# Two transformer layers: latent attention, routed experts, causal attention, chosen experts

A Trainium2 kernel in Tile, and a series of changes to it. Each change is traced through the code, then its result is given.

`two_layers` keeps all 2048 rows of `x` in SBUF and runs two attention layers, each followed by expert layers. Python generators hold the work: `beside` moves a main generator and a list of side generators one step per round, and that fixes the code order. In the second layer `heads` splits queries and keys into three bf16 parts, stores them to `parts_d`, and `fetch` loads them as nine products into one of three `qkp` pairs. Pass i of the last loop traces `maxima(i)` beside `attend(i - 1)`, while `fetch(i + 1)`, `choose` and `finish` run as side generators. Manual schedules keep the engines they name in program order, and the framework derives every wait from the tile accesses in code order.

## The inputs

The reference program's inputs, by name, type and shape:

~~~text
L0_attn_h_t: float32 [2, 1024, 128]
L0_attn_W_DQ: float32 [128, 32]
L0_attn_b_DQ: float32 [32]
L0_attn_W_UQ: float32 [32, 1024]
L0_attn_b_UQ: float32 [1024]
L0_attn_W_DKV: float32 [128, 32]
L0_attn_b_DKV: float32 [32]
L0_attn_W_UK: float32 [32, 1024]
L0_attn_b_UK: float32 [1024]
L0_attn_W_UV: float32 [32, 1024]
L0_attn_b_UV: float32 [1024]
L0_attn_W_QR: float32 [32, 256]
L0_attn_b_QR: float32 [256]
L0_attn_W_KR: float32 [128, 32]
L0_attn_b_KR: float32 [32]
L0_attn_W_O: float32 [1024, 128]
L0_attn_b_O: float32 [128]
L0_ffn_gate_w: float32 [8, 128]
L0_ffn_expert_gate: float32 [8, 352, 128]
L0_ffn_expert_up: float32 [8, 352, 128]
L0_ffn_expert_down: float32 [8, 128, 352]
L0_ffn_shared_gate: float32 [352, 128]
L0_ffn_shared_up: float32 [352, 128]
L0_ffn_shared_down: float32 [128, 352]
L1_attn_w_qkv: float32 [128, 384]
L1_attn_w_out: float32 [128, 128]
L1_ffn_Wr: float32 [128, 8]
L1_ffn_br: float32 [8]
L1_ffn_W1: float32 [8, 128, 128]
L1_ffn_b1: float32 [8, 128]
L1_ffn_W2: float32 [8, 128, 128]
L1_ffn_b2: float32 [8, 128]
~~~

## The kernel

This version passes the check below. Parts that the changes do not touch are left out, as marked.

~~~python
import math
from contextlib import ExitStack
from itertools import chain, islice, zip_longest
import ml_dtypes
import numpy as np
import concourse.bass as bass
import concourse.tile as tile
from concourse import mybir
from concourse.masks import make_identity
from concourse._compat import with_exitstack
F32 = mybir.dt.float32
BF16 = mybir.dt.bfloat16
I32 = mybir.dt.int32
AF = mybir.ActivationFunctionType
ALU = mybir.AluOpType
AX = mybir.AxisListType
PSUM = bass.MemoryType.PSUM
P = 128
B, S, D = 2, 1024, 128
NT = S // P
NTT = B * NT
NE = 8
LN_EPS = 1e-5
H0, DC, DR = 8, 32, 32
DA = DC + 1
QSCALE = 1.0 / math.sqrt(128 + DR)
FF = 352
FCH = ((0, 128), (128, 128), (256, 96))
WE = 2 * FF + 3 * D
NBLK = (2 * S + NE * (P - 1)) // P
H1, DH, NG = 16, 8, 4
SCALE1 = DH ** -0.5
MASKED = -(2.0 ** 100)
IN_ORDER = {mybir.EngineType.PE, mybir.EngineType.DVE, mybir.EngineType.Pool}
IN_ORDER.add(mybir.EngineType.SP)
ALL_IN_ORDER = IN_ORDER | {mybir.EngineType.Activation}
XB = 12
KP = 9 * DH
@with_exitstack
def two_layers(ctx: ExitStack, tc: tile.TileContext, a: dict, out: bass.AP):
    nc = tc.nc
    const = ctx.enter_context(tc.tile_pool(name="const", bufs=1))
    xt_pool = ctx.enter_context(tc.tile_pool(name="xt", bufs=2))
    small = ctx.enter_context(tc.tile_pool(name="small", bufs=3))
    ffn = ExitStack()
    w_ffn = ffn.enter_context(tc.tile_pool(name="w_ffn", bufs=1, side="right"))
    rt = ffn.enter_context(tc.tile_pool(name="rt", bufs=1, side="right"))
    x = const.tile([P, NTT, D], F32, name="x")
# ... lines 49 to 53 left out
    ident = const.tile([P, P], F32, name="ident")
    make_identity(nc, ident)
    identb = const.tile([P, P], BF16, name="identb")
    make_identity(nc, identb)
    mask_st = const.tile([P, P], BF16, name="mask_st")
# ... lines 59 to 63 left out
    mask_ts = const.tile([P, P], BF16, name="mask_ts")
# ... lines 65 to 69 left out
    mhalf = const.tile([P, NT], F32, name="mhalf")
    nc.gpsimd.memset(mhalf, -0.5)
    rev_i = const.tile([P, NE], I32, name="rev_i")
    nc.gpsimd.iota(rev_i, pattern=[[-1, NE]], base=NE, channel_multiplier=0)
    rev = const.tile([P, NE], F32, name="rev")
    nc.vector.tensor_copy(rev, rev_i)
    end_i = const.tile([P, 1], I32, name="end_i")
    nc.gpsimd.iota(end_i, pattern=[[0, 1]], base=NE * P, channel_multiplier=1)
    row_end = const.tile([P, 1], F32, name="row_end")
    nc.vector.tensor_copy(row_end, end_i)
    def load(name, shape, src):
        t = const.tile(shape, F32, name=name)
        nc.scalar.dma_start(t, src)
        return t
# ... lines 84 to 88 left out
    def layernorm_steps(b, bank, xt, keep=None, halves=(0, 1), fine=False, pool=False):
        stats = small.tile([P, NT, 6], F32, name="stats")
        mv = small.tile([P, NT, 2], F32, name="mv")
        rows = [4 * half + i for half in halves for i in range(4)]
        for n in rows:
            nc.vector.bn_stats(stats[:, n, :], x[:, b * NT + n, :])
            nc.vector.bn_aggr(mv[:, n, :], stats[:, n, :])
            if fine and n % 2:
                yield
        rstd = small.tile([P, len(rows)], F32, name="rstd")
        inverse = rsqrt_pool if pool else rsqrt_steps
        for _ in inverse(mv[:, rows[0] : rows[-1] + 1, 1], rstd, len(rows)):
            if fine:
                yield
        xns = []
        for m, n in enumerate(rows):
            if keep is None:
                xn = small.tile([P, D], F32, name="xn", bufs=4)
            else:
                xn = keep[:, n, 0:D]
            nc.vector.tensor_scalar(
                xn, x[:, b * NT + n, :], mv[:, n, 0:1], rstd[:, m : m + 1],
                ALU.subtract, ALU.mult,
            )
            xns.append(xn)
            if fine and n % 2:
                yield
        yield
        for h in range(len(halves)):
            tp = bank()
            for i in range(4):
                nc.tensor.transpose(tp[:, i * P : (i + 1) * P], xns[4 * h + i], ident)
            nc.scalar.copy(xt[:, h * 512 : (h + 1) * 512], tp)
            if fine:
                yield
        yield
    def rsqrt_steps(v, rstd, n):
        var = small.tile([P, n], F32, name="var")
        nc.vector.tensor_scalar(var, v, LN_EPS, None, ALU.add)
        half = small.tile([P, n], I32, name="vhalf")
# ... lines 129 to 132 left out
        fix = small.tile([P, n], F32, name="fix")
# ... lines 134 to 138 left out
    def rsqrt_pool(v, rstd, n):
        var = small.tile([P, n], F32, name="var")
        nc.gpsimd.tensor_scalar(var, v, LN_EPS, None, ALU.add)
        nc.gpsimd.tensor_tensor(rstd, var, mhalf[:, 0:n], ALU.pow)
        fix = small.tile([P, n], F32, name="fix")
# ... lines 144 to 147 left out
        for _ in range(2):
            yield
    def spread(steps, n):
        for _ in steps:
            for _ in range(n):
                yield
    def top2_steps(s, n, low, found):
        for k in range(2):
            top = small.tile([P, n], F32, name=f"top{k}")
            nc.vector.tensor_reduce(top, s, AX.X, ALU.max)
            hot = small.tile([P, n, NE], F32, name=f"hot{k}")
# ... lines 159 to 162 left out
            at = small.tile([P, n], F32, name=f"at{k}")
# ... lines 164 to 168 left out
            if k == 0:
                yield
                rest = small.tile([P, n, NE], F32, name="rest")
                nc.vector.scalar_tensor_tensor(rest, hot, low, s, ALU.mult, ALU.add)
                s = rest
    def top2(s, n, low):
        found = []
        for _ in top2_steps(s, n, low, found):
            pass
        return found
    def after(n, steps, every=1):
        for _ in range(n):
            yield
        yield from spread(steps, every)
    def hurry(steps, n):
        for k, _ in enumerate(steps):
            if k % n == n - 1:
                yield
    def once(f, *args):
        f(*args)
        yield
    def beside(main, extras, ends=False):
        for _ in main:
            extras = [e for e in extras if next(e, e) is not e]
        while ends and extras:
            extras = [e for e in extras if next(e, e) is not e]
        return extras
    wall = w_ffn.tile([P, NE + 1, WE], F32, name="wall")
# ... lines 197 to 199 left out
    u_pool = quot.enter_context(tc.tile_pool(name="u", bufs=2))
    w_vo = u_pool.tile([P, 2, D], F32, name="w_vo", bufs=1)
    late = []
    tri = rt.tile([P, P], BF16, name="tri")
# ... lines 204 to 208 left out
    onesq = rt.tile([P, P], BF16, name="onesq")
    nc.vector.memset(onesq, 1.0)
    before = rt.tile([P, NE, NE], F32, name="before")
# ... lines 212 to 216 left out
    def counted(name, shape, pattern, by_partition=0):
        t = rt.tile(shape, F32, name=name)
        i = rt.tile([P, P], I32, name="counted")
# ... lines 220 to 229 left out
    PAD = 4
    cums = [rt.tile([P, PAD + NT, NE], BF16, name=f"cum{i}") for i in range(4)]
# ... lines 232 to 234 left out
    def route(b, bank, spare):
        xn = spare().rearrange("p (n d) -> p n d", d=D)
        xt = xt_pool.tile([P, S], F32, name="xt")
# ... lines 238 to 246 left out
        top = small.tile([P, NT], F32, name="lmax")
        nc.vector.tensor_reduce(top, lg, AX.X, ALU.max)
        pr = rt.tile([P, NT, NE], F32, name="probs", bufs=2)
# ... lines 250 to 254 left out
        tot = small.tile([P, NT], F32, name="tot")
        nc.vector.tensor_reduce(tot, pr, AX.X, ALU.add)
        nc.vector.reciprocal(tot, tot)
        nc.vector.tensor_mul(pr, pr, tot.unsqueeze(2).to_broadcast(bc))
        yield
        found = []
# ... lines 261 to 271 left out
        yield
        yield
# ... lines 274 to 282 left out
        t8 = rt.tile([P, NE, NT], F32, name="t8", bufs=2)
        nc.vector.tensor_tensor(
            t8, rk[:, NT].unsqueeze(2).to_broadcast([P, NE, NT]), thr, ALU.is_gt
        )
        nb = rt.tile([P, NE], F32, name="nblk", bufs=2)
# ... lines 288 to 292 left out
        first = rt.tile([P, NE], F32, name="fblk", bufs=2)
        nc.vector.tensor_reduce(first, t8, AX.X, ALU.add)
        at = rt.tile([P, NT, NE], F32, name="place", bufs=2)
# ... lines 296 to 300 left out
        pf = rt.tile([P, 2, NT], F32, name="posf", bufs=2)
# ... lines 302 to 304 left out
        pos = const.tile([P, 2, NT], I32, name=f"pos{b}")
# ... lines 306 to 310 left out
        v = rt.tile([P, 2, NT], F32, name="v", bufs=2)
# ... lines 312 to 315 left out
        for k, (by, op) in enumerate(((P - 1, ALU.bitwise_and), (7, ALU.logical_shift_right))):
            ti = rt.tile([P, 2, NT], I32, name=f"part{k}")
            nc.vector.tensor_scalar(ti, pos, by, None, op)
            tf = rt.tile([P, 2, NT], F32, name=f"partf{k}")
# ... lines 320 to 322 left out
        rb = rt.tile([P, 2 * NT, 2, NBLK], F32, name="rb")
        def flat2(t):
            return t.rearrange("p k n -> p (k n)")
# ... lines 326 to 337 left out
        of = rt.tile([P, 2, NBLK], F32, name="of", bufs=2)
# ... lines 339 to 363 left out
        row = rt.tile([P, NBLK], I32, name=f"row{b}")
# ... lines 365 to 369 left out
        gone = rt.tile(bc, F32, name="gone")
# ... lines 371 to 373 left out
        ef = rt.tile([P, NBLK], F32, name="ef", bufs=2)
        nc.vector.tensor_reduce(ef, gone, AX.X, ALU.add)
        nc.vector.tensor_scalar(ef, ef, float(NE - 1), float(WE), ALU.min, ALU.mult)
        base = rt.tile([P, NBLK], I32, name=f"base{b}")
# ... lines 378 to 380 left out
    xb_pool = ffn.enter_context(tc.tile_pool(name="xb", bufs=XB, side="right"))
    xbs, turns = {}, set()
    def get(b):
        row = routed[b][3]
        for j in range(NBLK):
            while j >= XB and (b, (j - XB) // 4) not in turns:
                yield
            xb = xb_pool.tile([P, D], F32, name="xb")
            nc.gpsimd.indirect_dma_start(
                out=xb, out_offset=None, in_=xn_d[b],
                in_offset=bass.IndirectOffsetOnAxis(ap=row[:, j : j + 1], axis=0),
                bounds_check=S - 1, oob_is_err=True,
            )
            xbs[b, j] = xb
            yield
    with ExitStack() as att:
        ps = att.enter_context(tc.tile_pool(name="ps", bufs=3, space=PSUM))
        pn = att.enter_context(tc.tile_pool(name="pn", bufs=1, space=PSUM))
        pu = att.enter_context(tc.tile_pool(name="pu", bufs=1, space=PSUM))
        wa = att.enter_context(tc.tile_pool(name="wa", bufs=1))
        lat = att.enter_context(tc.tile_pool(name="lat", bufs=2))
        q_pool = att.enter_context(tc.tile_pool(name="q", bufs=6))
        e0_pool = att.enter_context(tc.tile_pool(name="e0", bufs=10))
        s_pool = att.enter_context(tc.tile_pool(name="s", bufs=4))
        def bank0():
            return ps.tile([P, 512], F32, tag="ps", name="bank0")
        def spare0():
            t = e0_pool.tile([P, 2, 512], F32, tag="ex0", name="spare")
            return t.rearrange("p a b -> p (a b)")
        quot_bank = [lambda: pn.tile([P, 512], F32, tag="pn", name="y")]
        w_up = q_pool.tile([P, 3, H0, DA], F32, tag="q2", name="w_up")
        nc.scalar.dma_start(w_up, a["w_up"])
        w_o = q_pool.tile([P, H0, D], F32, tag="q2", name="w_o")
        nc.scalar.dma_start(w_o, a["w_o"].rearrange("(h d) e -> d h e", d=P))
        g = wa.tile([DA, H0, DC + DR], F32, name="g")
# ... lines 416 to 427 left out
        gc = wa.tile([DA, H0], F32, name="gc")
        gp = ps.tile([P, H0, DA], F32, tag="ps", name="gp")
# ... lines 430 to 435 left out
        vo = ps.tile([P, 2, D], F32, tag="ps", name="vo")
# ... lines 437 to 444 left out
        bv = q_pool.tile([P, H0, P], F32, tag="q2", name="bv")
        nc.vector.tensor_copy(bv, w_up[:, 2, :, DC : DC + 1].to_broadcast([P, H0, P]))
        bo = ps.tile([P, D], F32, tag="ps", name="bo")
# ... lines 448 to 451 left out
        b_all = wa.tile([P, D], F32, name="b_all")
        nc.vector.tensor_tensor(b_all, bo, b_o, ALU.add)
        onesb = wa.tile([P, P], BF16, name="onesb")
        nc.vector.memset(onesb, 1.0)
        ones32 = wa.tile([P, DC], F32, name="ones32")
        nc.vector.memset(ones32, 1.0)
        mps = [wa.tile([P, 4, 4, 64], BF16, name=f"mp{i}") for i in range(2)]
        for t in mps:
            nc.gpsimd.memset(t, 0.0)
        mrs = [wa.tile([P, 2, S], BF16, name=f"mr{i}") for i in range(2)]
        ctx_b, qs, last_rows = {}, {}, {}
        def prepare(b):
            xt = xt_pool.tile([P, S], F32, name="xt")
            xn = e0_pool.tile([P, NT, D], F32, tag="ex0", name="xn0")
            yield from layernorm_steps(b, bank0, xt, xn)
            cq = lat.tile([DA, S], F32, name="cq")
            nc.gpsimd.memset(cq[DC:DA, :], 1.0)
            key2 = lat.tile([P, S], F32, name="key2")
            pq = ps.tile([P, S], F32, tag="ps", name="pcq")
            pk = ps.tile([P, S], F32, tag="ps", name="pk")
# ... lines 472 to 484 left out
            val = lat.tile([P, NT, DC], F32, name="val")
            pv = ps.tile([P, NT, DC], F32, tag="ps", name="pv")
# ... lines 487 to 494 left out
            cc = lat.tile([P, H0, NT], F32, name="cc")
            pc = ps.tile([P, NT, H0], F32, tag="ps", name="pc")
# ... lines 497 to 507 left out
        def queries(i):
            b, hg = divmod(i, 2)
            cq = ctx_b[b][0]
            qs[i] = []
            for pr in range(2):
                pq = ps.tile([P, S], F32, tag="ps", name="pq")
                h = 4 * hg + 2 * pr
                for c in range(2):
                    cols = slice(512 * c, 512 * (c + 1))
                    nc.tensor.matmul(
                        pq[:, cols], g[:, h : h + 2, :], cq[:, cols], start=True, stop=True
                    )
                q2 = q_pool.tile([P, S], F32, tag="q2", name="q2")
                nc.scalar.activation(q2, pq, AF.Copy, scale=QSCALE)
                qs[i].append(q2)
                yield
        def maxima0(i):
            b, hg = divmod(i, 2)
            _, key2, _, cc = ctx_b[b]
            mx2 = small.tile([P, 4, NT, 2], F32, name="mx2a", bufs=2)
            rows = None
            for st in range(NT):
                for c in range(2):
                    for pr in range(2):
                        sc = ps.tile([P, 2, 512], F32, tag="ps", name="sc")
# ... lines 533 to 546 left out
                if st % 4 == 3:
                    half = st // 4
                    sts = slice(4 * half, 4 * half + 4)
                    m4 = small.tile([P, 4, 4], F32, name="m4", bufs=2)
# ... lines 551 to 557 left out
                    for k in range(3):
                        nc.vector.tensor_copy(mp[:, :, :, k], m4)
                        if k < 2:
                            r = small.tile([P, 4, 4], F32, name=f"mq{k}", bufs=2)
                            nc.vector.tensor_tensor(r, m4, mp[:, :, :, k], ALU.subtract)
                            m4 = r
                    def rows(half=half, mp=mp):
                        pm = ps.tile([P, 2, 512], F32, tag="ps", name="pm")
# ... lines 566 to 576 left out
        def attend0(i):
# ... lines 578 to 580 left out
            def run():
                if late:
                    late.pop(0)()
            adder = nc.vector if i == 2 * B - 1 else nc.gpsimd
            for c in range(2):
# ... lines 586 to 588 left out
                for k in range(NT):
                    es = []
                    for pr in range(2):
                        sc = ps.tile([P, 2, 512], F32, tag="ps", name="sc")
# ... lines 593 to 604 left out
                        ex = e0_pool.tile([P, 2, 512], F32, name="ex0")
                        nc.scalar.activation(ex, sc, AF.Exp)
                        es.append(ex)
                        if k == 1:
                            t = s_pool.tile([P, 2, 512], F32, name="sum")
# ... lines 610 to 619 left out
                    if ud is None:
                        ud = pu.tile([P, 512], F32, tag="pu", name="ud")
# ... lines 622 to 631 left out
                def end(c=c, ud=ud, sums=sums, es=es, values=values):
                    values()
                    us = u_pool.tile([P, 2, 512], F32, name="us", bufs=1)
                    nc.scalar.copy(us[:, 0, :], ud)
                    den = pn.tile([P, 512], F32, tag="pn", name="den")
# ... lines 637 to 643 left out
                    ot = u_pool.tile([P, 512], F32, name="ot0", bufs=1)
                    def divide(n):
                        cs = slice(n * P, (n + 1) * P)
                        rden = u_pool.tile([P, P], F32, name="rden")
                        nc.vector.reciprocal(rden, us[:, 1, cs])
                        nc.vector.tensor_tensor(ot[:, cs], us[:, 0, cs], rden, ALU.mult)
# ... lines 650 to 663 left out
                    late.append(add)
                late.append(end)
            if i == 2 * B - 1:
                run()
# ... lines 668 to 672 left out
        for i in range(n + 1):
# ... lines 674 to 678 left out
            if i == n:
                ahead = chain(hurry(route(0, bank0, spare0), 2), get(0))
            def more():
                if i == 1:
                    yield from prepare(1)
                if i + 1 < n:
                    yield from queries(i + 1)
            passes.append(spread(more(), 4))
            if i < n:
                with tc.manual_schedule(engines={mybir.EngineType.PE}):
                    for _ in zip_longest(*passes):
                        pass
            else:
                with tc.manual_schedule(engines=IN_ORDER):
                    for _ in zip_longest(*passes):
                        next(ahead, None)
    ma = ctx.enter_context(tc.tile_pool(name="ma", bufs=2, space=PSUM, reuse_waits="tile"))
    sa = ctx.enter_context(tc.tile_pool(name="sa", bufs=3, space=PSUM, reuse_waits="tile"))
    pu1 = ctx.enter_context(tc.tile_pool(name="pu1", bufs=1, space=PSUM, reuse_waits="tile"))
    def banks():
        return ma.tile([P, 2, 512], F32, tag="ma", name="banks")
    def bank1():
        return sa.tile([P, 512], F32, tag="sa", name="bank1")
    hid = ffn.enter_context(tc.tile_pool(name="hid", bufs=2, side="right", reuse_waits="tile"))
    sgp = ffn.enter_context(tc.tile_pool(name="sg", bufs=2, side="right", reuse_waits="tile"))
    blk = ffn.enter_context(tc.tile_pool(name="blk", bufs=2, side="right", reuse_waits="tile"))
    hds = [blk.tile([P, 3 * D], F32, name=f"hds{i}", bufs=1) for i in range(3)]
    for t in hds:
        nc.gpsimd.memset(t[:, FF:], 0.0)
    def shared(b):
        xt = routed[b][0]
        for gi in range(2):
            cols = slice(512 * gi, 512 * (gi + 1))
            n0 = b * NT + 4 * gi
            hd = hid.tile([P, 3, 512], F32, name="hd")
            for c, (f0, fn) in enumerate(FCH):
                gu = ma.tile([P, 2, 512], F32, tag="ma", name="gu")
                for s in range(2):
                    nc.tensor.matmul(
                        gu[:fn, s, :], wall[:, 0, FF * s + f0 : FF * s + f0 + fn],
                        xt[:, cols], start=True, stop=True,
                    )
                sl = sgp.tile([P, 512], F32, name="sl")
                nc.scalar.activation(sl[:fn], gu[:fn, 0, :], AF.Silu)
                nc.vector.tensor_mul(hd[:fn, c, :], sl[:fn], gu[:fn, 1, :])
                yield
            yield
            acc = bank1().rearrange("p (n d) -> p n d", d=D)
            for i in range(4):
                for c, (f0, fn) in enumerate(FCH):
                    c0 = 2 * FF + D * c
                    nc.tensor.matmul(
                        acc[:, i, :], hd[:fn, c, i * P : (i + 1) * P],
                        wall[:fn, 0, c0 : c0 + D], start=(c == 0), stop=(c == 2),
                    )
            nc.vector.tensor_add(x[:, n0 : n0 + 4, :], acc, x[:, n0 : n0 + 4, :])
    flat = wall.rearrange("p e w -> p (e w)")
    def blocks(b):
# ... lines 737 to 740 left out
        def turn(gi):
            j, m = groups[gi]
            tp = bank1()
            for i in range(m):
                nc.tensor.transpose(tp[:, i * P : (i + 1) * P], xbs[b, j + i], ident)
            xbt = blk.tile([P, 4 * P], F32, name="xbt")
            nc.scalar.copy(xbt[:, : m * P], tp[:, : m * P])
            xbts[gi] = xbt
            turns.add((b, gi))
        def up(j):
            e0 = nc.values_load(
                base[0:1, j : j + 1], engines=[mybir.EngineType.PE],
                min_val=WE, max_val=NE * WE,
                skip_runtime_bounds_check_because="a minimum bounds the expert",
            )
            e0s[j] = e0
            gu = ma.tile([P, 2, 512], F32, tag="ma", name="gub")
            for s in range(2):
                nc.tensor.matmul(
                    gu[:, s, 0:FF], xbts[j // 4][:, (j % 4) * P : (j % 4 + 1) * P],
                    flat[:, bass.ds(e0 + FF * s, FF)], start=True, stop=True,
                )
            sl = sgp.tile([P, FF], F32, name="slb")
            nc.scalar.activation(sl, gu[:, 0, 0:FF], AF.Silu)
            nc.vector.tensor_mul(hds[j % 3][:, 0:FF], sl, gu[:, 1, 0:FF])
        hts = {}
        def mid(j):
            ht = bank1()[:, 0 : 3 * P].rearrange("p (c n) -> p c n", n=P)
            for c in range(3):
                nc.tensor.transpose(
                    ht[:, c, :], hds[j % 3][:, c * P : (c + 1) * P], ident
                )
            h = blk.tile([P, 3, P], F32, name="hts")
            nc.scalar.copy(h, ht)
            hts[j] = h
        ybs = {}
        def down(j):
            gi = j // 4
            if gi not in ybs:
                ybs[gi] = blk.tile([P, 4, D], F32, name="yb")
            y = pu1.tile([P, D], F32, tag="pu1", name="yblk")
            for c, (f0, fn) in enumerate(FCH):
                nc.tensor.matmul(
                    y, hts[j][:fn, c, :],
                    flat[:fn, bass.ds(e0s[j] + (2 * FF + D * c), D)],
                    start=(c == 0), stop=(c == 2),
                )
            nc.vector.tensor_scalar(
                ybs[gi][:, j % 4, :], y, weight[:, j : j + 1], None, ALU.mult
            )
            j0, m = groups[gi]
            if j == j0 + m - 1:
                nc.sync.dma_start(back[:, j0 : j0 + m], ybs[gi][:, :m])
        turn(0)
        for j in range(NBLK + 2):
            if j < NBLK:
                if j % 4 == 2 and j // 4 + 1 < len(groups):
                    turn(j // 4 + 1)
                up(j)
            if 0 <= j - 1 < NBLK:
                mid(j - 1)
            if 0 <= j - 2:
                down(j - 2)
            yield
    def combine(b, half):
        pos = routed[b][1]
        for k in range(2):
            for n in range(4 * half, 4 * half + 4):
                nc.gpsimd.indirect_dma_start(
                    out=x[:, b * NT + n, :], out_offset=None, in_=ys_d[b],
                    in_offset=bass.IndirectOffsetOnAxis(ap=pos[:, k, n : n + 1], axis=0),
                    bounds_check=NBLK * P - 1, oob_is_err=True, compute_op=ALU.add,
                )
                yield
    def quotients():
        quot_bank[0] = bank1
        while late:
            late.pop(0)()
            if len(late) % 2 == 0:
                yield
    def spare1():
        return hid.tile([P, 3, 512], F32, tag="hd", name="spare")[:, 0:2].rearrange("p a b -> p (a b)")
    def experts():
        yield from blocks(0)
        passed.append("blocks")
        yield from shared(0)
        passed.append("shared")
        yield from shared(1)
        yield from blocks(1)
    passed = []
    def rows1():
        yield from hurry(route(1, bank1, spare1), 3)
        rows = get(1)
        while "blocks" not in passed:
            next(rows, None)
            yield
        for _ in range(2):
            next(rows, None)
            yield
        for half in range(2):
            for n, _ in enumerate(combine(0, half)):
                if n % 2:
                    next(rows, None)
                yield
            passed.append(half)
        yield from rows
    main = experts()
    extras = [ahead, quotients(), after(3, rows1())]
    with tc.manual_schedule(engines=ALL_IN_ORDER):
        extras = beside(islice(main, 8), extras)
    quot.close()
    early = ctx.enter_context(tc.tile_pool(name="early", bufs=1, reuse_waits="tile"))
    rope = ctx.enter_context(tc.tile_pool(name="rope", bufs=2, reuse_waits="tile"))
    qkp = [
        [early.tile([P, 4, S], BF16, name=f"{n}p{i}") for n in ("q", "k")] for i in range(3)
    ]
    WH, HV = 32, DH + 1
    vps = [early.tile([P, NT, H1 * HV + WH], F32, name=f"vp{b}") for b in range(B)]
    for t in vps:
        nc.gpsimd.memset(t, 1.0)
    ct = early.tile([P, S], F32, name="ct")
    nc.scalar.dma_start(ct, a["cos_t"])
    st_ = early.tile([P, S], F32, name="st")
    nc.scalar.dma_start(st_, a["sin_t"])
    ones1 = early.tile([1, P], F32, name="ones1")
# ... lines 866 to 868 left out
    def heads(b, half, xt):
        cols = slice(512 * half, 512 * (half + 1))
        yield from layernorm_steps(b, bank1, xt[:, cols], None, (half,), True, b == 1)
        if half == 0:
            first = early.tile([P, P], F32, name=f"first{b}")
            nc.vector.tensor_copy(first, xt[:, 0:1].to_broadcast([P, P]))
            firsts[b] = first
        def turned(i):
            ta = rope.tile([P, 512], F32, name="ta")
            tb = rope.tile([P, 512], F32, name="tb")
            pab = banks()
            for k, w in enumerate((w_qkv, w_rot)):
                nc.tensor.matmul(
                    pab[:, k, :], w[:, D * i : D * (i + 1)], xt[:, cols],
                    start=True, stop=True,
                )
            yield
            nc.vector.tensor_tensor(ta, pab[:, 0, :], ct[:, cols], ALU.mult)
            nc.vector.tensor_tensor(tb, pab[:, 1, :], st_[:, cols], ALU.mult)
            eng, lag = (nc.gpsimd, 2) if b else (nc.vector, 1)
            eng.tensor_tensor(ta, ta, tb, ALU.add)
            for k in range(3):
                for _ in range(lag):
                    yield
                h = rope.tile([P, 512], BF16, name=f"qk{k}")
                nc.scalar.copy(h, ta)
                nc.sync.dma_start(parts_d[b][i, k, :, cols], h)
                if b == 0 and half == 1:
                    due.append(fetch(0, [(k, i)]))
                if k < 2:
                    yield
                    eng.tensor_tensor(ta, ta, h, ALU.subtract)
            yield
        due = []
        for _ in zip_longest(turned(0), chain([0], turned(1))):
            yield
            while len(due) > 2:
                next(due.pop(0))
        for f in due:
            yield
            next(f)
        if half:
            pv = banks().rearrange("p a (n d) -> p (a n) d", d=D)
            for n in range(NT):
                nc.tensor.matmul(
                    pv[:, n, :], xt[:, n * P : (n + 1) * P], w_qkv[:, 2 * D : 3 * D],
                    start=True, stop=True,
                )
            nc.scalar.copy(
                vps[b][:, :, 0 : H1 * HV].rearrange("p n (h d) -> p n h d", d=HV)[:, :, :, 0:DH],
                pv.rearrange("p n (h d) -> p n h d", d=DH),
            )
            yield
    def wait_for(what, steps):
        while what not in passed:
            yield
        yield from steps
    def fetch(i, whats=None):
        b, gr = divmod(i, NG)
        rows = slice(4 * DH * gr, 4 * DH * (gr + 1))
        for k, what in whats or [(k, what) for k in range(3) for what in range(2)]:
            for n in range(3):
                pair = 3 * k + n if what == 0 else 3 * n + k
                nc.sync.dma_start(
                    qkp[i % 3][what][DH * pair : DH * (pair + 1)].rearrange("d j s -> d (j s)"),
                    parts_d[b][what, k, rows, :].rearrange("(d j) s -> d (j s)", j=4),
                )
            yield
    def halves(i):
        return (1, 0) if i < B * NG - 1 else (0, 1)
    def maxima(i):
        qp, kp = qkp[i % 3]
        mx = small.tile([P, 4, NT], F32, name="mx")
        mx2 = small.tile([P, 4, NT // 2, 2], F32, name="mx2")
# ... lines 943 to 963 left out
        def send(half, mp):
            tp = sa.tile([48, P], BF16, tag="sa", name="tp_m")
            nc.tensor.transpose(tp, mp.rearrange("p k j n -> p (k j n)"), identb)
            mt = small.tile([48, P], BF16, name="mt")
            nc.vector.tensor_copy(mt, tp)
            md = tc.dram_tile([48, P], BF16, name=f"md{i}_{half}")
            nc.sync.dma_start(md, mt)
            nc.sync.dma_start(
                qp[KP : KP + 3, :, 512 * half : 512 * (half + 1)].rearrange(
                    "k j (n s) -> k j n s", s=P
                ),
                md.rearrange("(k j n) s -> k j n s", k=3, j=4),
            )
        def take():
            if ready and ready[0][0] == 0:
                ready.pop()[1]()
            elif ready:
                ready[0][0] -= 1
        for half in halves(i):
            for st in range(4 * half + 3, 4 * half - 1, -1):
                for c in range(half + 1):
                    w = min(st * P + P - 512 * c, 512)
                    for heads in ((0, 1, 2, 3),) if w <= 256 else ((0, 1), (2, 3)):
                        tile_of(st, c, heads)
                        take()
# ... lines 989 to 993 left out
            mp = small.tile([P, 3, 4, 4], BF16, name="mp")
            rest = m4
            for k in range(3):
                if k < 2:
                    nc.gpsimd.tensor_copy(mp[:, k], rest)
                    r = small.tile([P, 4, 4], F32, name=f"mr{k}") if k == 0 else mp[:, 2]
                    nc.gpsimd.tensor_tensor(r, rest, mp[:, k], ALU.subtract)
                    rest = r
            ready.append([1, lambda half=half, mp=mp: send(half, mp)])
            yield
        late.append(ready.pop()[1])
    def both_heads(b, xt):
        halves = [heads(b, half, xt) for half in range(2)]
        ready = [2 * b + half for half in range(2)]
        return [wait_for(n, after(6 if b == 0 else 3, h)) for n, h in zip(ready, halves)]
    def heads0():
        xt = xt_pool.tile([P, S], F32, name="xt")
        for _ in hurry(zip_longest(*both_heads(0, xt)), 2):
            yield
        yield
        passed.append("fetched")
        yield from after(4, fetch(1))
    def results1():
        for half in range(2):
            yield from spread(combine(1, half), 2)
            passed.append(2 + half)
    def heads1():
        xt = xt_pool.tile([P, S], F32, name="xt")
        for _ in zip_longest(*both_heads(1, xt)):
            yield
    late = []
    first_maxima = wait_for("fetched", maxima(0))
    with tc.manual_schedule(engines=ALL_IN_ORDER):
        for _, kp in qkp:
            nc.sync.dma_start(kp[KP : KP + 3].rearrange("k j s -> k (j s)"), a["ones"])
        extras += [heads0(), first_maxima]
        extras = beside(main, extras)
        extras += [results1(), heads1()]
        while first_maxima in extras:
            extras = beside(islice([0], 1), extras)
    ffn.close()
    u1_pool = ctx.enter_context(tc.tile_pool(name="u1", bufs=6, reuse_waits="tile"))
    e_pool = ctx.enter_context(tc.tile_pool(name="e", bufs=17, reuse_waits="tile"))
    o_pool = ctx.enter_context(tc.tile_pool(name="o", bufs=2, reuse_waits="tile"))
    f_pool = ctx.enter_context(tc.tile_pool(name="f", bufs=2, reuse_waits="tile"))
    us = {}
    def attend(i):
        b, gr = divmod(i, NG)
        qp, kp = qkp[i % 3]
        us[i] = u1_pool.tile([P, S], F32, name="u1")
        up = None
        steps = [(c, k) for c in halves(i) for k in range(4 * c + 4)]
        for n, (c, k) in enumerate(steps):
            t0 = k * P
            c0, lo, hi = 512 * c, max(512 * c, t0), 512 * c + 512
            w = hi - lo
            m = 1 if w > 256 else 2
            es = []
            for j0 in range(0, 4, m):
                sc = bank1().rearrange("p (m w) -> p m w", m=m)
                for j in range(m):
                    nc.tensor.matmul(
                        sc[:, j, 0:w], kp[0 : KP + 3, j0 + j, t0 : t0 + P],
                        qp[0 : KP + 3, j0 + j, lo:hi], start=True, stop=True,
                    )
                ex = e_pool.tile([P, 512], F32, name="ex").rearrange("p (m w) -> p m w", m=m)
                nc.scalar.activation(ex[:, :, 0:w], sc[:, :, 0:w], AF.Exp, scale=SCALE1)
                if lo == t0:
                    on = ex[:, :, 0:P]
                    nc.gpsimd.affine_select(
                        out=on, in_=on, compare_op=ALU.is_ge, fill=0.0, base=0,
                        pattern=[[0, m], [1, P]], channel_multiplier=-1,
                    )
                es += [ex[:, j, 0:w] for j in range(m)]
                if m == 1 and j0 == 1:
                    yield
            if n % 2 == 0:
                flush()
            if k == 0:
                up = pu1.tile([P, 512], F32, tag="pu1", name="up")
            def values(c=c, k=k, lo=lo, c0=c0, es=es, up=up, end=(t0 + P == hi)):
                for j in range(4):
                    h = HV * (4 * gr + j)
                    nc.tensor.matmul(
                        up[WH * j : WH * (j + 1), lo - c0 :],
                        vps[b][:, k, h : h + WH], es[j],
                        start=(k == 0), stop=end,
                    )
                if end:
                    nc.scalar.copy(us[i][:, 512 * c : 512 * (c + 1)], up)
            late.append(values)
            yield
    def flush():
        for f in late:
            f()
        late.clear()
    chosen = {}
    def choose(b):
        pv = bank1()
        nc.tensor.matmul(
            pv[:, 0:P], w_qkv[:, 2 * D : 3 * D], firsts[b], start=True, stop=True
        )
        v0 = f_pool.tile([P, P], F32, name="v0")
        nc.vector.tensor_copy(v0, pv[:, 0:P])
        yield
        pr = bank1()
        nc.tensor.matmul(pr[:, 0:D], v0, w_out1, start=True, stop=False)
        nc.tensor.matmul(pr[:, 0:D], ones1, x[0:1, b * NT, :], start=False, stop=True)
        r0 = f_pool.tile([P, D], F32, name="r0")
        nc.vector.tensor_copy(r0, pr[:, 0:D])
        stats = f_pool.tile([P, 6], F32, name="rstats")
        mv = f_pool.tile([P, 2], F32, name="rmv")
        nc.vector.bn_stats(stats, r0)
        nc.vector.bn_aggr(mv, stats)
        rstd = f_pool.tile([P, 1], F32, name="rrstd")
        yield from rsqrt_pool(mv[:, 1:2], rstd, 1)
        nc.vector.tensor_scalar(r0, r0, mv[:, 0:1], rstd, ALU.subtract, ALU.mult)
        yield
        yield
        pt = bank1()
        nc.tensor.transpose(pt[:, 0:P], r0, ident)
        rt0 = f_pool.tile([P, P], F32, name="rt0")
        nc.vector.tensor_copy(rt0, pt[:, 0:P])
        yield
        rt = bank1()
        nc.tensor.matmul(rt[:, :NE], rt0, w_r, start=True, stop=True)
        rs = small.tile([P, 1, NE], F32, name="rs")
        nc.vector.tensor_tensor(rs[:, 0, :], rt[:, :NE], b_r, ALU.add)
        w1, w2, b1, b2 = [], [], [], []
        for k, (_, _, at) in enumerate(top2(rs, 1, -3.0e38)):
            row = f_pool.tile([P, 1], I32, name=f"row{k}")
            nc.vector.tensor_scalar(row, at, float(-P), row_end, ALU.mult, ALU.add)
            ex = f_pool.tile([P, 1], I32, name=f"exp{k}")
            nc.vector.tensor_scalar(ex, at, -1.0, float(NE), ALU.mult, ALU.add)
            for kept, name, src, idx, width, last in (
                (w1, "w1", "w1", row, D, NE * D - 1), (b1, "b1", "b1", row, 1, NE * D - 1),
                (w2, "w2", "w2", row, D, NE * D - 1), (b2, "b2", "b2", ex, D, NE - 1),
            ):
                t = f_pool.tile([P, width], F32, name=f"{name}_{k}")
                nc.gpsimd.indirect_dma_start(
                    out=t, out_offset=None, in_=a[src],
                    in_offset=bass.IndirectOffsetOnAxis(ap=idx, axis=0),
                    bounds_check=last, oob_is_err=True,
                )
                kept.append(t)
                yield
        yield
        bsum = f_pool.tile([P, D], F32, name="bsum")
        nc.gpsimd.tensor_tensor(bsum, b2[0], b2[1], ALU.add)
        nc.gpsimd.tensor_scalar(bsum, bsum, 0.5, None, ALU.mult)
        chosen[b] = (w1, w2, b1, bsum)
        yield
    def finish(b, half):
        ot = o_pool.tile([P, 512], F32, name="ot")
        for i in range(4):
            s0 = (4 * half + i) * P
            tp = bank1().rearrange("p (h d) -> p h d", d=WH)
            for gr in range(NG):
                nc.tensor.transpose(
                    tp[:, 4 * gr : 4 * gr + 4, :], us[NG * b + gr][:, s0 : s0 + P], ident
                )
            yield
            rden = small.tile([P, H1], F32, name="rden")
            nc.vector.reciprocal(rden, tp[:, :, DH])
            o = o_pool.tile([P, H1 * DH], F32, name="o")
            nc.vector.tensor_tensor(
                o.rearrange("p (h d) -> p h d", d=DH), tp[:, :, 0:DH],
                rden.unsqueeze(2).to_broadcast([P, H1, DH]), ALU.mult,
            )
            yield
            po = bank1()
            nc.tensor.transpose(po[:, 0:P], o, ident)
            nc.scalar.copy(ot[:, i * P : (i + 1) * P], po[:, 0:P])
            yield
        py = bank1().rearrange("p (n d) -> p n d", d=D)
        for i in range(4):
            nc.tensor.matmul(
                py[:, i, :], ot[:, i * P : (i + 1) * P], w_out1, start=True, stop=True
            )
        n0 = b * NT + 4 * half
        nc.vector.tensor_add(x[:, n0 : n0 + 4, :], py, x[:, n0 : n0 + 4, :])
        yield
        xt = o_pool.tile([P, 512], F32, name="xth")
        yield from layernorm_steps(b, bank1, xt, None, (half,), True, True)
        w1, w2, b1, bsum = chosen[b]
        nc.vector.tensor_tensor(
            x[:, n0 : n0 + 4, :], x[:, n0 : n0 + 4, :],
            bsum.unsqueeze(1).to_broadcast([P, 4, D]), ALU.add,
        )
        hs = []
        for k in range(2):
            ph = bank1()
            nc.tensor.matmul(ph, w1[k], xt, start=True, stop=True)
            hk = f_pool.tile([P, 512], F32, name=f"h{k}", bufs=1)
            nc.scalar.activation(hk, ph, AF.Gelu, bias=b1[k])
            hs.append(hk)
            yield
        py = bank1().rearrange("p (n d) -> p n d", d=D)
        for i in range(4):
            for k in range(2):
                nc.tensor.matmul(
                    py[:, i, :], hs[k][:, i * P : (i + 1) * P], w2[k],
                    start=(k == 0), stop=(k == 1),
                )
        res = f_pool.tile([P, 4, D], F32, name="res")
        nc.vector.scalar_tensor_tensor(
            res, py, 0.5, x[:, n0 : n0 + 4, :], ALU.mult, ALU.add
        )
        nc.sync.dma_start(
            out[n0 * P : (n0 + 4) * P, :].rearrange("(n p) d -> p n d", p=P), res
        )
        yield
    n = B * NG
    for i in range(1, n + 1):
        passes = []
        if i < n:
            passes.append(maxima(i))
        passes.append(attend(i - 1))
        if i + 1 < n:
            extras.append(after(1, fetch(i + 1)))
        b, gr = divmod(i, NG)
        if gr == 1:
            extras.append(after(4, choose(b), 3))
        if gr == 0:
            first, other = halves(i - 1)
            extras.append(after(18 if first else 9, finish(b - 1, first)))
            extras.append(after(30, finish(b - 1, other)))
        with tc.manual_schedule(engines=ALL_IN_ORDER if i < 4 else IN_ORDER):
            extras = beside(zip_longest(*passes), extras)
            if i == n:
                flush()
                extras = beside((), extras, True)
def kernel(**inputs):
    import numpy as np
    import concourse.bacc as bacc
    from concourse.bass_utils import run_bass_kernel_spmd
    i = {k: np.asarray(v) for k, v in inputs.items()}
    def l0(k):
        return i["L0_attn_" + k]
    def with_bias(w):
        return np.concatenate([l0("W_" + w), l0("b_" + w)[None]], axis=0)
    def ffn(w):
        return np.concatenate([i["L0_ffn_shared_" + w][None], i["L0_ffn_expert_" + w]], axis=0)
    def by_column(w):
        return w.reshape(-1, w.shape[1] // (4 * DH), 4, DH).swapaxes(2, 3).reshape(w.shape)
# ... lines 1239 to 1242 left out
    arrays = {
# ... lines 1244 to 1268 left out
        "cos_t": by_column(np.tile(np.cos(freqs), (1, 2 * H1))).T,
        "sin_t": by_column(
            np.tile(np.concatenate([-np.sin(freqs), np.sin(freqs)], axis=1), (1, H1))
# ... lines 1272 to 1282 left out
    args = {
        k[3:-5]: nc.dram_tensor(k, v.shape, mybir.dt.from_np(v.dtype), kind="ExternalInput").ap()
        for k, v in arrays.items()
    }
    out = nc.dram_tensor("out_0_dram", (B * S, D), F32, kind="ExternalOutput").ap()
# ... lines 1288 to 1292 left out
~~~

## The check

Each version is built for the chip and then run in the instruction-level simulator with its race detector on. The run must end, and the outputs must be finite and agree with the reference within bounds. A version can fail by a data race (a PSUM bank conflict among them), a semaphore race, a deadlock, NaN or inf, wrong values, a read of memory that it has not written, or a refusal by the build. The simulator fills memory that was never written with NaN and refuses most reads of bytes that still belong to an earlier tile. Tile gives a tile its slot at its first write; tiles of one tag take their slots in the order in which the code first writes them, while other ready work may be reordered; a deadlock over slots is found when the kernel is built.

## Change 1, to the kernel above

~~~diff
--- before.py
+++ after.py
@@ -902,7 +902,7 @@
         due = []
         for _ in zip_longest(turned(0), chain([0], turned(1))):
             yield
-            while len(due) > 2:
+            while len(due) > 1:
                 next(due.pop(0))
         for f in due:
             yield
~~~

The change makes `heads` issue each queued `fetch(0, [(k, i)])` as soon as more than one is waiting in `due`, where before it took more than two. Two things are to be checked: whether each such `fetch` reads `parts_d[0]` only after the stores of both halves of that part, and whether the in-order SP queue never waits in a `fetch` for work that needs a later SP store.

In half 1, `fetch(0, [(k, i)])` enters `due` right behind `nc.sync.dma_start(parts_d[b][i, k, :, cols], h)`. Half 0 runs the same steps, is released by mark 0 ahead of mark 1, and stands first in `zip_longest`, so its store of the same part is already traced. With `lag` 1, `turned(0)` stores in calls 3, 5 and 7, and `turned(1)` in calls 4, 6 and 8. At `> 1` the first fetch comes after call 4, behind both stores it reads. Queue order alone does not land a store (the Trainium skill, "DMA: Bandwidth & Descriptors"), but a read of stores traced before it gets a wait on their completion.

On SP each fetch therefore waits for stores in front of it and, where it is the first to write a tile of `qkp[0]`, for tiles of closed pools that held the space. The stores wait for `nc.scalar.copy(h, ta)` and vector work, and all of this is traced earlier. The rows of `qkp[0]` that it writes have had no reader. Five fetches leave in the loop and one in `for f in due:`, so all six precede `passed.append("fetched")`, which releases `maxima(0)`.

Verdict: it passes the check.

Result: the version passed the check.

## Change 2, to the kernel above

~~~diff
--- before.py
+++ after.py
@@ -1152,7 +1152,6 @@
                 nc.tensor.transpose(
                     tp[:, 4 * gr : 4 * gr + 4, :], us[NG * b + gr][:, s0 : s0 + P], ident
                 )
-            yield
             rden = small.tile([P, H1], F32, name="rden")
             nc.vector.reciprocal(rden, tp[:, :, DH])
             o = o_pool.tile([P, H1 * DH], F32, name="o")
@@ -1174,7 +1173,9 @@
         nc.vector.tensor_add(x[:, n0 : n0 + 4, :], py, x[:, n0 : n0 + 4, :])
         yield
         xt = o_pool.tile([P, 512], F32, name="xth")
-        yield from layernorm_steps(b, bank1, xt, None, (half,), True, True)
+        for m, _ in enumerate(layernorm_steps(b, bank1, xt, None, (half,))):
+            for _ in range(5 - 4 * m):
+                yield
         w1, w2, b1, bsum = chosen[b]
         nc.vector.tensor_tensor(
             x[:, n0 : n0 + 4, :], x[:, n0 : n0 + 4, :],
@@ -1210,7 +1211,7 @@
             passes.append(maxima(i))
         passes.append(attend(i - 1))
         if i + 1 < n:
-            extras.append(after(1, fetch(i + 1)))
+            extras.append(after(3, once(fetch, i + 1, nc.sync)))
         b, gr = divmod(i, NG)
         if gr == 1:
             extras.append(after(4, choose(b), 3))
~~~

The change drops a yield in `finish`, runs its `layernorm_steps` coarsely with the vector-engine inverse root, and queues the later loads as `once(fetch, i + 1, nc.sync)`. Two things are to be checked: whether the four `xn` slots are released without a circular wait when two `finish` generators interleave, and whether `qkp[(i + 1) % 3]` is loaded before `maxima(i + 1)` and `attend(i + 1)` read it.

The tag `xn` has `bufs=4`. A coarse `layernorm_steps` writes four `xn` tiles, yields, and transposes them when resumed. `range(5 - 4 * m)` puts five rounds between the two. The `finish` generators of batch 0 start after 18 and 30 rounds, those of batch 1 after 9 and 30, so they are 12 or 21 rounds apart. The first one's transposes are traced before the second one writes, and the slots close no circle.

`fetch` contains `yield`, so `f(*args)` in `once` only builds a generator, which nothing advances. No `dma_start` of its body is issued. `nc.sync` would also bind to `whats`, a second fault, but the body that would use it is never entered.

`heads` and `heads0` still advance `fetch(0)` and `fetch(1)`. `fetch(2)`, queued at i = 1, was the first to fill `qkp[2]`. That pair now gets only rows 72 to 74, from `a["ones"]` and `send`. At i = 2 `maxima(2)` takes `qkp[2]`, and `attend(2)` wants `qp[0 : KP + 3, j0 + j, lo:hi]`: 72 of 75 rows have no writer, and their bytes are not this tile's.

Verdict: it reads memory that it has not written, or goes out of bounds.

Result: the version read memory that it had not written, or went out of bounds.

~~~text
RuntimeError: Attempt to read data for sbuf tensor qp2_3271 (id: 398) accessed memory that's potentially conflicting with
  - key2_314 (line 469, id: 65)
~~~

## Change 3, to the kernel above

This one passes the check and is taken as given; some later changes start from it.

~~~diff
--- before.py
+++ after.py
@@ -269,8 +269,8 @@
             nc.vector.tensor_tensor(
                 cums[i + 1][:, PAD:], cums[i][:, PAD:], cums[i][:, PAD - m : PAD + NT - m], ALU.add
             )
-        yield
-        yield
+        for _ in range(4):
+            yield
         rk = bank()[:, 0 : (NT + 1) * NE].rearrange("p (n e) -> p n e", e=NE)
         nc.tensor.matmul(rk[:, 0:NT], tri, h0[:, PAD:], start=True, stop=False)
         nc.tensor.matmul(
@@ -838,9 +838,8 @@
             next(rows, None)
             yield
         for half in range(2):
-            for n, _ in enumerate(combine(0, half)):
-                if n % 2:
-                    next(rows, None)
+            for _ in hurry(combine(0, half), 2):
+                next(rows, None)
                 yield
             passed.append(half)
         yield from rows
@@ -993,11 +992,12 @@
                 nc.vector.tensor_tensor(m4, mx2[:, :, :, 0], mx2[:, :, :, 1], ALU.min)
             mp = small.tile([P, 3, 4, 4], BF16, name="mp")
             rest = m4
+            eng = nc.gpsimd if i else nc.vector
             for k in range(3):
                 if k < 2:
-                    nc.gpsimd.tensor_copy(mp[:, k], rest)
+                    eng.tensor_copy(mp[:, k], rest)
                     r = small.tile([P, 4, 4], F32, name=f"mr{k}") if k == 0 else mp[:, 2]
-                    nc.gpsimd.tensor_tensor(r, rest, mp[:, k], ALU.subtract)
+                    eng.tensor_tensor(r, rest, mp[:, k], ALU.subtract)
                     rest = r
             ready.append([1, lambda half=half, mp=mp: send(half, mp)])
             yield
@@ -1005,24 +1005,26 @@
     def both_heads(b, xt):
         halves = [heads(b, half, xt) for half in range(2)]
         ready = [2 * b + half for half in range(2)]
-        return [wait_for(n, after(6 if b == 0 else 3, h)) for n, h in zip(ready, halves)]
+        return [wait_for(n, after(wait, h)) for n, h, wait in zip(ready, halves, (3, 3) if b else (10, 16))]
     def heads0():
         xt = xt_pool.tile([P, S], F32, name="xt")
         for _ in hurry(zip_longest(*both_heads(0, xt)), 2):
             yield
-        yield
+        for _ in range(3):
+            yield
         passed.append("fetched")
         yield from after(4, fetch(1))
     def results1():
         for half in range(2):
-            yield from spread(combine(1, half), 2)
+            yield from combine(1, half)
             passed.append(2 + half)
     def heads1():
         xt = xt_pool.tile([P, S], F32, name="xt")
         for _ in zip_longest(*both_heads(1, xt)):
             yield
+        passed.append("heads1")
     late = []
-    first_maxima = wait_for("fetched", maxima(0))
+    first_maxima = wait_for("fetched", hurry(maxima(0), 2))
     with tc.manual_schedule(engines=ALL_IN_ORDER):
         for _, kp in qkp:
             nc.sync.dma_start(kp[KP : KP + 3].rearrange("k j s -> k (j s)"), a["ones"])
@@ -1145,25 +1147,30 @@
         yield
     def finish(b, half):
         ot = o_pool.tile([P, 512], F32, name="ot")
-        for i in range(4):
-            s0 = (4 * half + i) * P
-            tp = bank1().rearrange("p (h d) -> p h d", d=WH)
-            for gr in range(NG):
-                nc.tensor.transpose(
-                    tp[:, 4 * gr : 4 * gr + 4, :], us[NG * b + gr][:, s0 : s0 + P], ident
-                )
-            yield
-            rden = small.tile([P, H1], F32, name="rden")
-            nc.vector.reciprocal(rden, tp[:, :, DH])
-            o = o_pool.tile([P, H1 * DH], F32, name="o")
-            nc.vector.tensor_tensor(
-                o.rearrange("p (h d) -> p h d", d=DH), tp[:, :, 0:DH],
-                rden.unsqueeze(2).to_broadcast([P, H1, DH]), ALU.mult,
-            )
-            yield
-            po = bank1()
-            nc.tensor.transpose(po[:, 0:P], o, ident)
-            nc.scalar.copy(ot[:, i * P : (i + 1) * P], po[:, 0:P])
+        tps, os = {}, {}
+        for i in range(6):
+            if i < 4:
+                s0 = (4 * half + i) * P
+                tp = bank1().rearrange("p (h d) -> p h d", d=WH)
+                for gr in range(NG):
+                    nc.tensor.transpose(
+                        tp[:, 4 * gr : 4 * gr + 4, :], us[NG * b + gr][:, s0 : s0 + P], ident
+                    )
+                tps[i] = tp
+            if 0 <= i - 1 < 4:
+                tp = tps[i - 1]
+                rden = small.tile([P, H1], F32, name="rden")
+                nc.vector.reciprocal(rden, tp[:, :, DH])
+                o = o_pool.tile([P, H1 * DH], F32, name="o")
+                nc.vector.tensor_tensor(
+                    o.rearrange("p (h d) -> p h d", d=DH), tp[:, :, 0:DH],
+                    rden.unsqueeze(2).to_broadcast([P, H1, DH]), ALU.mult,
+                )
+                os[i - 1] = o
+            if i >= 2:
+                po = bank1()
+                nc.tensor.transpose(po[:, 0:P], os[i - 2], ident)
+                nc.scalar.copy(ot[:, (i - 2) * P : (i - 1) * P], po[:, 0:P])
             yield
         py = bank1().rearrange("p (n d) -> p n d", d=D)
         for i in range(4):
@@ -1210,14 +1217,14 @@
             passes.append(maxima(i))
         passes.append(attend(i - 1))
         if i + 1 < n:
-            extras.append(after(1, fetch(i + 1)))
+            extras.append(after(1, wait_for("heads1" if i + 1 == NG else "fetched", fetch(i + 1))))
         b, gr = divmod(i, NG)
         if gr == 1:
             extras.append(after(4, choose(b), 3))
         if gr == 0:
             first, other = halves(i - 1)
             extras.append(after(18 if first else 9, finish(b - 1, first)))
-            extras.append(after(30, finish(b - 1, other)))
+            extras.append(after(30 if i < n else 21, finish(b - 1, other)))
         with tc.manual_schedule(engines=ALL_IN_ORDER if i < 4 else IN_ORDER):
             extras = beside(zip_longest(*passes), extras)
             if i == n:
~~~

## Change 4, on top of change 3

~~~diff
--- before.py
+++ after.py
@@ -867,7 +867,7 @@
     firsts = {}
     def heads(b, half, xt):
         cols = slice(512 * half, 512 * (half + 1))
-        yield from layernorm_steps(b, bank1, xt[:, cols], None, (half,), True, b == 1)
+        yield from layernorm_steps(b, bank1, xt[:, cols], None, (half,), True)
         if half == 0:
             first = early.tile([P, P], F32, name=f"first{b}")
             nc.vector.tensor_copy(first, xt[:, 0:1].to_broadcast([P, P]))
@@ -892,20 +892,12 @@
                 h = rope.tile([P, 512], BF16, name=f"qk{k}")
                 nc.scalar.copy(h, ta)
                 nc.sync.dma_start(parts_d[b][i, k, :, cols], h)
-                if b == 0 and half == 1:
-                    due.append(fetch(0, [(k, i)]))
                 if k < 2:
                     yield
                     eng.tensor_tensor(ta, ta, h, ALU.subtract)
             yield
-        due = []
         for _ in zip_longest(turned(0), chain([0], turned(1))):
             yield
-            while len(due) > 2:
-                next(due.pop(0))
-        for f in due:
-            yield
-            next(f)
         if half:
             pv = banks().rearrange("p a (n d) -> p (a n) d", d=D)
             for n in range(NT):
~~~

The change makes `heads` use the vector-engine inverse root for both batches and removes the `due` list with its `fetch(0, [(k, i)])` calls. Two things are to be checked: whether `qkp[0]` is filled from `parts_d[0]` before `maxima(0)` and `attend(0)` read it, and whether the `small` tiles of `rsqrt_steps` rotate without a circular wait when the two halves of batch 1 interleave.

The only call that loads pair 0 for group 0 was `due.append(fetch(0, [(k, i)]))`. What remains is `fetch(1)` in `heads0` and `fetch(i + 1)` from i = 1 on, so groups 1 to 7. `qkp[0]` is next filled by `fetch(3)`, queued at i = 2. Until then its `kp` receives `a["ones"]` in rows 72 to 74, and its `qp` receives only what `send` puts in the same three rows.

`first_maxima` waits for `"fetched"`, and `heads0` still appends that mark although nothing was fetched. `maxima(0)` then takes `qp, kp = qkp[i % 3]`, and `attend(0)` multiplies `qp[0 : KP + 3, j0 + j, lo:hi]`. Rows 0 to 71 of the 75 have no writer. `early` is opened after `quot.close()`, over space that closed pools used, so such a read meets bytes of an earlier tile.

In `rsqrt_steps` each half takes one `var`, one `vhalf` and one `fix`. `small` has `bufs=3`, so the two halves of batch 1 hold two different slots and neither waits for the other. The missing load of `qkp[0]` decides.

Verdict: it reads memory that it has not written, or goes out of bounds.

Result: the version read memory that it had not written, or went out of bounds.

~~~text
RuntimeError: Attempt to read data for sbuf tensor qp0_3267 (id: 394) accessed memory that's potentially conflicting with
  - us_2943 (line 634, id: 350)
~~~

## Change 5, on top of change 3

~~~diff
--- before.py
+++ after.py
@@ -1022,7 +1022,6 @@
         xt = xt_pool.tile([P, S], F32, name="xt")
         for _ in zip_longest(*both_heads(1, xt)):
             yield
-        passed.append("heads1")
     late = []
     first_maxima = wait_for("fetched", hurry(maxima(0), 2))
     with tc.manual_schedule(engines=ALL_IN_ORDER):
@@ -1217,7 +1216,7 @@
             passes.append(maxima(i))
         passes.append(attend(i - 1))
         if i + 1 < n:
-            extras.append(after(1, wait_for("heads1" if i + 1 == NG else "fetched", fetch(i + 1))))
+            extras.append(after(1, fetch(i + 1)))
         b, gr = divmod(i, NG)
         if gr == 1:
             extras.append(after(4, choose(b), 3))
~~~

The change removes the `"heads1"` mark and queues `fetch(i + 1)` in the last loop with a delay of one step and no gate. Two things are to be checked: whether every store to `parts_d[1]` that `fetch(NG)` reads is issued before that fetch, and whether `fetch(NG)` writes `qkp[1]` only after the last reads by `attend(1)`.

Count rounds of `beside` from `extras += [results1(), heads1()]`. `yield from combine(1, half)` issues one gather a round, eight per half, so mark 3 is set in round 17. After three rounds `heads(1, 1)` starts in round 20. The printed yields of its `layernorm_steps` and `rsqrt_pool` are nine, so `turned(0)` starts in round 29. With `lag` 2 it stores in calls 4, 7 and 10, and `turned(1)` one round later each: the last store is in round 39. Half 0 is eight rounds ahead. `attend(0)` and `attend(1)` have 12 steps each, eight of them with two yields, so passes 1 and 2 give at least 40 rounds. `after(1, fetch(i + 1))` at i = 3 spends one more, and `fetch(NG)` starts in round 42 or later, behind every store.

`attend(1)` issues its reads of `qkp[1]` in pass 2; the `values` it leaves in `late` read `vps` and `es`. `fetch(NG)` is traced in pass 3, so its writes wait for those reads. Its six groups take rounds 2 to 7 of a pass with at least 20, ahead of `maxima(NG)`.

Verdict: it passes the check.

Result: the version passed the check.

## Change 6, on top of change 5

~~~diff
--- before.py
+++ after.py
@@ -703,8 +703,6 @@
     sgp = ffn.enter_context(tc.tile_pool(name="sg", bufs=2, side="right", reuse_waits="tile"))
     blk = ffn.enter_context(tc.tile_pool(name="blk", bufs=2, side="right", reuse_waits="tile"))
     hds = [blk.tile([P, 3 * D], F32, name=f"hds{i}", bufs=1) for i in range(3)]
-    for t in hds:
-        nc.gpsimd.memset(t[:, FF:], 0.0)
     def shared(b):
         xt = routed[b][0]
         for gi in range(2):
@@ -781,7 +779,7 @@
             y = pu1.tile([P, D], F32, tag="pu1", name="yblk")
             for c, (f0, fn) in enumerate(FCH):
                 nc.tensor.matmul(
-                    y, hts[j][:fn, c, :],
+                    y, hds[j % 3][:fn, c * P : (c + 1) * P],
                     flat[:fn, bass.ds(e0s[j] + (2 * FF + D * c), D)],
                     start=(c == 0), stop=(c == 2),
                 )
@@ -792,15 +790,13 @@
             if j == j0 + m - 1:
                 nc.sync.dma_start(back[:, j0 : j0 + m], ybs[gi][:, :m])
         turn(0)
-        for j in range(NBLK + 2):
+        for j in range(NBLK + 1):
             if j < NBLK:
                 if j % 4 == 2 and j // 4 + 1 < len(groups):
                     turn(j // 4 + 1)
                 up(j)
-            if 0 <= j - 1 < NBLK:
-                mid(j - 1)
-            if 0 <= j - 2:
-                down(j - 2)
+            if j:
+                down(j - 1)
             yield
     def combine(b, half):
         pos = routed[b][1]
@@ -1016,7 +1012,7 @@
         yield from after(4, fetch(1))
     def results1():
         for half in range(2):
-            yield from combine(1, half)
+            yield from spread(combine(1, half), 2)
             passed.append(2 + half)
     def heads1():
         xt = xt_pool.tile([P, S], F32, name="xt")
~~~

The change removes the `hds` memset and the `mid` step, lets `down` take `hds[j % 3]` directly as the stationary operand, and spreads `combine(1, half)` over twice the steps. Two things are to be checked: whether the columns of `hds` that `down` reads are all written, and whether the partition axis of `hds[j % 3]` is the hidden dimension that `flat[:fn]` carries on its partitions.

`hds` tiles have `3 * D` = 384 columns. `up` writes `hds[j % 3][:, 0:FF]`, columns 0 to 351, and the memset of `t[:, FF:]` is gone, so columns 352 to 383 have no writer. `down(0)`, traced at j = 1, reads `hds[0]`. Its matmuls for c = 0 and c = 1 stay within columns 0 to 255. For c = 2 it takes columns 256 to 383, 32 of them unwritten. `blk` opens after the attention pools closed, so those bytes are not this tile's, and the read is refused in the first block of batch 0. On a chip the stale columns would enter rows 96 to 127 of `y`.

A matmul computes `lhsT.T @ rhs` over the partitions (the Trainium skill, "TensorE: Matmul & The Clock Gate"). `up` leaves the block's rows on the partitions of `hds`, while `flat[:fn]` has the hidden index there. Without the transposes of `mid`, the sum pairs unrelated axes. That second fault shows only when outputs are compared. The spread `combine(1, half)` is traced after `blocks(1)`. The refused read comes before both.

Verdict: it reads memory that it has not written, or goes out of bounds.

Result: the version read memory that it had not written, or went out of bounds.

~~~text
RuntimeError: Attempt to read data for sbuf tensor hds0_2983 (id: 352) accessed memory that's potentially conflicting with
  - ex0_2862 (line 605, id: 338)
~~~
